# A change to a kernel

A Trainium2 kernel in raw Bass. Each change is traced through the code before it is run; then its result is given, and at the end why.

## The inputs

From the reference program:

~~~python
kernel_name = 'mk_dlrm_tower_d1_rec_r8_86a3d9'
~~~

The reference program's inputs, by name, type and shape:

~~~text
dense_ctx: float32 [2048, 16]
ids: int32 [2048, 27]
tbl_0: float32 [1000, 128]
tbl_1: float32 [125000, 128]
tbl_2: float32 [1000, 128]
tbl_3: float32 [1250, 128]
tbl_4: float32 [12500, 128]
tbl_5: float32 [1250, 128]
tbl_6: float32 [12500, 128]
tbl_7: float32 [1250, 128]
tbl_8: float32 [1250, 128]
tbl_9: float32 [1250, 128]
tbl_10: float32 [12500, 128]
tbl_11: float32 [1000, 128]
tbl_12: float32 [1000, 128]
tbl_13: float32 [1000, 128]
tbl_14: float32 [1250, 128]
tbl_15: float32 [12500, 128]
tbl_16: float32 [1250, 128]
tbl_17: float32 [1000, 128]
tbl_18: float32 [12500, 128]
tbl_19: float32 [1000, 128]
tbl_20: float32 [1000, 128]
tbl_21: float32 [12500, 128]
tbl_22: float32 [1250, 128]
tbl_23: float32 [1250, 128]
tbl_24: float32 [1000, 128]
tbl_25: float32 [1000, 128]
tbl_26: float32 [1000, 128]
W_top1: float32 [3823, 512]
b_top1: float32 [512]
W_top2: float32 [512, 256]
b_top2: float32 [256]
W_top3: float32 [256, 1]
~~~

## The kernel

This version passes the check below.

~~~python
from contextlib import ExitStack
import numpy as np
import concourse.bass as bass
from concourse import mybir
F32 = mybir.dt.float32
F32R = mybir.dt.float32r
ALU = mybir.AluOpType
ACT = mybir.ActivationFunctionType
P = 128
NF = 27
BATCH, DENSE, H1, H2 = 2048, 16, 512, 256
NC = BATCH // P
NPAIR = NF * (NF - 1) // 2
SHIFTS = NPAIR // NF
TAIL = NPAIR + DENSE + 1
KT = -(-TAIL // P)
KLAST = TAIL - (KT - 1) * P
NK = NF + KT
GROUP = 4
NG = -(-NF // GROUP)
FP = 32
Q = P // FP
QUADS = P // (Q * Q)
SLOTS = 18
AHEAD = 6
STAGE = 4
def features(g):
    return range(g * GROUP, min((g + 1) * GROUP, NF))
def mlp_tower(nc, t, out):
    ids = t["ids"].rearrange("(c p) f -> c p f", p=P)
    dense = t["dense_ctx"].rearrange("(c t j) d -> c j t d", t=FP, j=Q)
    with ExitStack() as ctx:
        def sb(name, shape, dt=F32):
            return ctx.enter_context(nc.sbuf_tensor(name, shape, dt))
        def psum(name, shape):
            return ctx.enter_context(nc.psum_tensor(name, shape, F32))
        def sem(name):
            return ctx.enter_context(nc.semaphore(name))
        w1h = sb("w1_high", [P, NK, H1], F32R)
        w1l = sb("w1_low", [P, NK, H1], F32R)
        xs = [sb(f"x_split{i}", [P, 2, P, FP], F32R) for i in range(2)]
        rows = sb("rows", [P, SLOTS, P])
        AW = (NF + SHIFTS) * NF
        arena = sb("arena", [P, AW + 2 * H1])
        w_stage = arena[:, 0:STAGE * H1].rearrange("p (s n) -> p s n", s=STAGE)
        d_feat = arena[:, 0:NF * FP].rearrange("p (g t) -> p g t", t=FP)
        full = arena[:, 0:AW].rearrange("p (g f) -> p g f", f=NF)
        d_samp = arena[:, AW:AW + NF * FP].rearrange("p (g f) -> p g f", f=FP)
        h1 = arena[:, AW:AW + H1]
        h1t = arena[:, AW + H1:AW + 2 * H1].rearrange("p (k b) -> p k b", b=P)
        h2 = arena[:, AW:AW + H2]
        packed = sb("packed", [P, KT * P])
        zh = sb("pairs_high", [P, KT, P], F32R)
        zl = sb("pairs_low", [P, KT, P], F32R)
        w2 = sb("w2", [P, H1 // P, H2])
        b2 = sb("b2", [P, H2])
        w3 = sb("w3", [P, H2])
        ident = sb("ident", [P, P])
        idx = [sb(f"idx{i}", [P, NF], t["ids"].dtype) for i in range(2)]
        y = sb("y", [P, NC])
        yt = sb("y_turned", [NC, P])
        acc = [psum(f"acc{i}", [P, H1]) for i in range(2)]
        xt = psum("x_turned_bank", [P, GROUP, P])
        gram = [psum(f"gram{i}", [P, Q, 2, P]) for i in range(2)]
        misc = psum("misc", [P, H1])
        misc_turn = misc[:, :].rearrange("p (k b) -> p k b", b=P)
        gathered = [sem(f"gathered{s}") for s in range(SLOTS)]
        idx_in = [sem(f"idx_in{i}") for i in range(2)]
        w_in = [sem(f"w_in{s}") for s in range(STAGE)]
        w_high, w_low = sem("w_high"), sem("w_low")
        ident_in, consts_in, cleared = sem("ident_in"), sem("consts_in"), sem("cleared")
        dense_in, slots_freed = sem("dense_in"), sem("slots_freed")
        x_turned, x_high, x_low = sem("x_turned"), sem("x_high"), sem("x_low")
        gram_done, gram_read = sem("gram_done"), sem("gram_read")
        gram_half = sem("gram_half")
        d_turned, full_done, pack_done = sem("d_turned"), sem("full_done"), sem("pack_done")
        pair_turned, pair_high, pair_low = sem("pair_turned"), sem("pair_high"), sem("pair_low")
        acc_done, h1_done = sem("acc_done"), sem("h1_done")
        h1_turned, h1t_done = sem("h1_turned"), sem("h1t_done")
        fc2_done, h2_done, y_done = sem("fc2_done"), sem("h2_done"), sem("y_done")
        y_turned, y_copied, stored = sem("y_turned"), sem("y_copied"), sem("stored")
        CONSTS = 3 * 16
        def slot_of(par, f):
            n = par * NF + f
            return n % SLOTS, n // SLOTS
        USES = 2 * NF // SLOTS
        block = ctx.enter_context(nc.Block())
        @block.sync
        def _(sp):
            def load_ids(m, par, c):
                sp.dma_start(idx[par][:, :], ids[c]).then_inc(idx_in[par], 16)
            def load_dense(c):
                for j in range(Q):
                    sp.dma_start(packed[FP * j:FP * j + FP, NPAIR:NPAIR + DENSE],
                                 dense[c, j]).then_inc(dense_in, 16)
            load_ids(0, 0, 0)
            sp.dma_start(ident[:, :], t["ident"]).then_inc(ident_in, 16)
            load_ids(0, 1, 1)
            for k in range(NK):
                if k >= STAGE:
                    sp.wait_ge(w_low, k - STAGE + 1)
                if k < NF:
                    sp.dma_start(w_stage[:, k % STAGE], t["w1"][k * P:(k + 1) * P]).then_inc(w_in[k % STAGE], 16)
                else:
                    n = P if k < NK - 1 else KLAST
                    a = (k - NF) * P
                    sp.dma_start(w_stage[0:n, k % STAGE], t["w1_tail"][a:a + n]).then_inc(w_in[k % STAGE], 16)
                if k == 4 * GROUP:
                    sp.dma_start(w2[:, :, :], t["W_top2"].rearrange("(k p) n -> p k n", p=P)).then_inc(consts_in, 16)
                    sp.dma_start(b2[:, :], t["b_top2"].to_broadcast([P, H2])).then_inc(consts_in, 16)
                    sp.dma_start(w3[:, :], t["W_top3"].to_broadcast([P, H2])).then_inc(consts_in, 16)
            sp.wait_ge(cleared, 1)
            load_dense(0)
            def chunk(m, par, last=False):
                c = 2 * m + par
                if not last:
                    sp.wait_ge(x_turned, (c + 1) * NF)
                    load_ids(m, par, c + 2)
                if not (last and par == 1):
                    sp.wait_ge(pair_turned, c + 1)
                    load_dense(c + 1)
            with sp.Fori(0, NC // 2 - 1) as m:
                for par in range(2):
                    chunk(m, par)
            for par in range(2):
                chunk(NC // 2 - 1, par, last=True)
            sp.wait_ge(y_copied, 1)
            sp.dma_start(out.rearrange("(c p) o -> c (p o)", p=P), yt[:, :]).then_inc(stored, 16)
            sp.wait_ge(stored, 16)
        @block.gpsimd
        def _(pool):
            def gathers(m, par, first=False):
                pool.wait_ge(idx_in[par], 16 * (m + 1))
                for f in range(NF):
                    slot, _ = slot_of(par, f)
                    n = par * NF + f - SLOTS
                    if n >= 0 or not first:
                        pool.wait_ge(x_turned, m * (2 * NF) + n + 1)
                    if not first:
                        pool.sem_inc(slots_freed, 1)
                    nc.gpsimd.indirect_dma_start(
                        rows[:, slot, :], None, t[f"tbl_{f}"],
                        bass.IndirectOffsetOnAxis(ap=idx[par][:, f:f + 1], axis=0),
                    ).then_inc(gathered[slot], 16)
            for par in range(2):
                gathers(0, par, first=True)
            with pool.Fori(1, NC // 2) as m:
                for par in range(2):
                    gathers(m, par)
        @block.tensor
        def _(pe):
            def turn(m, par, f):
                slot, use = slot_of(par, f)
                pe.wait_ge(gathered[slot], (m * USES + use + 1) * 16)
                if f % GROUP == 0 and not (isinstance(m, int) and m == 0 and par == 0 and f == 0):
                    pe.wait_ge(x_low, (m * 2 + par) * NG + f // GROUP)
                nc.tensor.transpose(xt[:, f % GROUP, :], rows[:, slot, :], ident[:, :]).then_inc(x_turned, 1)
            def turn_group(m, par, g):
                for f in features(g):
                    turn(m, par, f)
            def fc1(m, par, fs, first=False):
                for f in fs:
                    if f == 0 and not first:
                        pe.wait_ge(h1_done, m * 2 + par - 1)
                    if f % GROUP == 0:
                        pe.wait_ge(x_low, (m * 2 + par) * NG + f // GROUP + 1)
                    if first and par == 0:
                        pe.wait_ge(w_low, f + 1)
                    xh, xl = xs[par][:, 0, :, f], xs[par][:, 1, :, f]
                    nc.tensor.matmul(acc[par][:, :], xh, w1h[:, f, :], start=f == 0, stop=False)
                    nc.tensor.matmul(acc[par][:, :], xh, w1l[:, f, :], start=False, stop=False)
                    nc.tensor.matmul(acc[par][:, :], xl, w1h[:, f, :], start=False, stop=False)
            def grams(m, par, q):
                if isinstance(m, int) and m == 0 and par == 0 and q < 2:
                    pe.wait_ge(cleared, 1)
                else:
                    pe.wait_ge(gram_read, (m * 2 + par) * QUADS + q - 1)
                for i in range(Q):
                    s = (q * Q + i) * Q
                    mm = nc.tensor.matmul(gram[q % 2][:, i, :, :], xs[par][:, 0, s:s + Q, :],
                                          xs[par][:, :, s:s + Q, :], start=True, stop=True)
                mm.then_inc(gram_done, 1)
            def turn_pairs(m, par, c):
                pe.wait_ge(pack_done, c + 1)
                pe.wait_ge(dense_in, (c + 1) * (Q * 16))
                if not (isinstance(c, int) and c == 0):
                    pe.wait_ge(h2_done, c)
                for k in range(KT):
                    tr = nc.tensor.transpose(misc_turn[:, k, :], packed[:, k * P:(k + 1) * P], ident[:, :])
                tr.then_inc(pair_turned, 1)
            def fc1_pairs(m, par, c):
                pe.wait_ge(pair_high, c + 1)
                if isinstance(c, int) and c == 0:
                    pe.wait_ge(w_low, NK)
                size = [P] * (KT - 1) + [KLAST]
                for k, n in enumerate(size):
                    nc.tensor.matmul(acc[par][:, :], zh[0:n, k, :], w1h[0:n, NF + k, :], start=False, stop=False)
                    nc.tensor.matmul(acc[par][:, :], zh[0:n, k, :], w1l[0:n, NF + k, :], start=False, stop=False)
                pe.wait_ge(pair_low, c + 1)
                for k, n in enumerate(size):
                    mm = nc.tensor.matmul(acc[par][:, :], zl[0:n, k, :], w1h[0:n, NF + k, :],
                                          start=False, stop=k == KT - 1)
                mm.then_inc(acc_done, 1)
            def turn_h1(c):
                pe.wait_ge(h1_done, c + 1)
                for k in range(H1 // P):
                    tr = nc.tensor.transpose(misc_turn[:, k, :], h1[:, k * P:(k + 1) * P], ident[:, :])
                tr.then_inc(h1_turned, 1)
            def fc2(c):
                pe.wait_ge(h1t_done, c + 1)
                if isinstance(c, int) and c == 0:
                    pe.wait_ge(consts_in, CONSTS)
                for k in range(H1 // P):
                    mm = nc.tensor.matmul(misc[:, 0:H2], h1t[:, k, :], w2[:, k, :], start=k == 0, stop=k == H1 // P - 1)
                mm.then_inc(fc2_done, 1)
            def before(m, par):
                return (m, 0) if par else (m - 1, 1)
            def chunk(m, par, first=False, last=False):
                c = 2 * m + par
                pm, pp = before(m, par)
                for g in range(NG):
                    fs = features(g)
                    turn_group(*((m, par, g + 1) if g + 1 < NG else (m, 1, 0) if par == 0 else (m + 1, 0, 0)))
                    if g == 0 and not first:
                        turn_h1(c - 2)
                    if g < QUADS // 2:
                        grams(pm, pp, 2 * g)
                    if g == 6:
                        fc1_pairs(pm, pp, c - 1)
                    fc1(m, par, fs[:2], first)
                    if g < QUADS // 2:
                        grams(pm, pp, 2 * g + 1)
                    if g == 1 and not first:
                        fc2(c - 2)
                    if g == 5:
                        turn_pairs(pm, pp, c - 1)
                    fc1(m, par, fs[2:], first)
            def first_chunk():
                turn_group(0, 0, 0)
                for g in range(NG):
                    fs, ahead = list(features(g)), list(features(g + 1)) if g + 1 < NG else []
                    for f in ahead[:2]:
                        turn(0, 0, f)
                    fc1(0, 0, fs[:1], first=True)
                    for f in ahead[2:]:
                        turn(0, 0, f)
                    fc1(0, 0, fs[1:], first=True)
                turn_group(0, 1, 0)
            def last_chunk():
                m, c = NC // 2 - 1, NC - 1
                turn_group(m, 1, 1)
                turn_h1(c - 2)
                for q in range(QUADS):
                    grams(m, 0, q)
                    fc1(m, 1, [q])
                    if q == 2:
                        turn_group(m, 1, 2)
                    if q == 4:
                        fc2(c - 2)
                    if q == 5:
                        turn_group(m, 1, 3)
                fc1(m, 1, [8])
                turn_group(m, 1, 4)
                fc1(m, 1, [9, 10])
                turn_group(m, 1, 5)
                fc1(m, 1, [11, 12])
                turn_group(m, 1, 6)
                fc1(m, 1, [13])
                turn_pairs(m, 0, c - 1)
                fc1(m, 1, [14, 15])
                fc1_pairs(m, 0, c - 1)
                grams(m, 1, 0)
                fc1(m, 1, [16])
                grams(m, 1, 1)
                turn_h1(c - 1)
                grams(m, 1, 2)
                fc1(m, 1, [17])
                grams(m, 1, 3)
                grams(m, 1, 4)
                fc2(c - 1)
                grams(m, 1, 5)
                grams(m, 1, 6)
                fc1(m, 1, [18])
                grams(m, 1, 7)
                fc1(m, 1, range(19, NF))
                turn_pairs(m, 1, c)
                fc1_pairs(m, 1, c)
                turn_h1(c)
                fc2(c)
            pe.wait_ge(ident_in, 16)
            first_chunk()
            chunk(0, 1, first=True)
            with pe.Fori(1, NC // 2 - 1) as m:
                for par in range(2):
                    chunk(m, par)
            chunk(NC // 2 - 1, 0)
            last_chunk()
            pe.wait_ge(y_done, NC)
            nc.tensor.transpose(misc[0:NC, 0:P], y[:, :], ident[:, :]).then_inc(y_turned, 1)
        @block.scalar
        def _(act):
            def high(m, par, g):
                n = len(features(g))
                a = g * GROUP
                act.wait_ge(x_turned, (m * 2 + par) * NF + a + n)
                nc.scalar.copy(xs[par][:, 0, :, a:a + n].rearrange("p s f -> p f s"), xt[:, 0:n, :]).then_inc(x_high, 1)
            def w_split(k):
                n = P if k < NK - 1 else KLAST
                act.wait_ge(w_in[k % STAGE], 16 * (k // STAGE + 1))
                nc.scalar.copy(w1h[0:n, k, :], w_stage[0:n, k % STAGE, :]).then_inc(w_high, 1)
            def half_high(c, q):
                act.wait_ge(gram_done, c * QUADS + q + 1)
                if q == 0:
                    if isinstance(c, int) and c == 0:
                        act.wait_ge(w_low, NK)
                    else:
                        act.wait_ge(pack_done, c)
                for j in range(Q):
                    a = FP * j
                    d = d_feat[a:a + FP, :, q * Q:(q + 1) * Q].rearrange("p g t -> p t g")
                    ins = nc.scalar.mul(d, gram[q % 2][a:a + FP, :, 0, a:a + NF], 0.5)
                ins.then_inc(gram_half, 1)
            def pack(c):
                act.wait_ge(full_done, 2 * (c + 1))
                if not (isinstance(c, int) and c == 0):
                    act.wait_ge(pair_turned, c)
                diagonals = bass.AP(full.tensor, full.offset + NF, [list(full.ap[0]), [NF, SHIFTS], [NF + 1, NF]])
                nc.scalar.copy(packed[:, 0:NPAIR].rearrange("p (k f) -> p k f", f=NF), diagonals).then_inc(pack_done, 1)
            def pairs_high(c):
                act.wait_ge(pair_turned, c + 1)
                nc.scalar.copy(zh[:, :, :].rearrange("p k (t j) -> p k j t", j=Q),
                               misc_turn[:, 0:KT, :].rearrange("p k (j t) -> p k j t", j=Q)).then_inc(pair_high, 1)
            def relu1(par, c):
                act.wait_ge(acc_done, c + 1)
                nc.scalar.activation(h1, acc[par][:, :], ACT.Relu).then_inc(h1_done, 1)
            def h1_copy(c):
                act.wait_ge(h1_turned, c + 1)
                nc.scalar.copy(h1t, misc_turn[:, :, :]).then_inc(h1t_done, 1)
            def chunk(m, par, first=False):
                c = 2 * m + par
                for g in range(NG):
                    high(*((m, par, g + 1) if g + 1 < NG else (m, 1, 0) if par == 0 else (m + 1, 0, 0)))
                    if g == 0 and not first:
                        h1_copy(c - 2)
                    if g < QUADS // 2:
                        half_high(c - 1, 2 * g)
                        half_high(c - 1, 2 * g + 1)
                    if g == 4:
                        pack(c - 1)
                    if g == 5:
                        pairs_high(c - 1)
                    if g == 6:
                        relu1(1 - par, c - 1)
            def first_chunk():
                k = 0
                for g in range(NG):
                    for k in range(k, min(g * GROUP + AHEAD, NK)):
                        w_split(k)
                    k = min(g * GROUP + AHEAD, NK)
                    high(0, 0, g)
                high(0, 1, 0)
            def last_chunk():
                m, c = NC // 2 - 1, NC - 1
                high(m, 1, 1)
                h1_copy(c - 2)
                for q in range(QUADS):
                    half_high(c - 1, q)
                    if q == 2:
                        high(m, 1, 2)
                    if q == 5:
                        high(m, 1, 3)
                high(m, 1, 4)
                pack(c - 1)
                high(m, 1, 5)
                high(m, 1, 6)
                pairs_high(c - 1)
                relu1(0, c - 1)
                half_high(c, 0)
                half_high(c, 1)
                h1_copy(c - 1)
                for q in range(2, QUADS):
                    half_high(c, q)
                pack(c)
                pairs_high(c)
                relu1(1, c)
                h1_copy(c)
            first_chunk()
            chunk(0, 1, first=True)
            with act.Fori(1, NC // 2 - 1) as m:
                for par in range(2):
                    chunk(m, par)
            chunk(NC // 2 - 1, 0)
            last_chunk()
        @block.vector
        def _(dve):
            def low(m, par, g):
                n = len(features(g))
                a = g * GROUP
                dve.wait_ge(x_high, (m * 2 + par) * NG + g + 1)
                nc.vector.tensor_tensor(xs[par][:, 1, :, a:a + n].rearrange("p s f -> p f s"), xt[:, 0:n, :],
                                        xs[par][:, 0, :, a:a + n].rearrange("p s f -> p f s").bitcast(F32),
                                        ALU.subtract).then_inc(x_low, 1)
            def w_split(k):
                n = P if k < NK - 1 else KLAST
                dve.wait_ge(w_high, k + 1)
                nc.vector.tensor_tensor(w1l[0:n, k, :], w_stage[0:n, k % STAGE, :], w1h[0:n, k, :].bitcast(F32),
                                        ALU.subtract).then_inc(w_low, 1)
            def add_low(c, q):
                dve.wait_ge(gram_half, c * QUADS + q + 1)
                for j in range(Q):
                    a = FP * j
                    d = d_feat[a:a + FP, :, q * Q:(q + 1) * Q].rearrange("p g t -> p t g")
                    ins = nc.vector.tensor_tensor(d, gram[q % 2][a:a + FP, :, 1, a:a + NF], d, ALU.add)
                ins.then_inc(gram_read, 1)
            def fill_full(c):
                dve.wait_ge(gram_read, (c + 1) * QUADS)
                if not (isinstance(c, int) and c == 0):
                    dve.wait_ge(h2_done, c)
                    dve.wait_ge(y_done, c)
                nc.vector.transpose(d_samp.rearrange("p g f -> p (g f)"), d_feat.rearrange("p g t -> p (g t)")).then_inc(d_turned, 1)
                dve.wait_ge(d_turned, c + 1)
                for a, n in ((0, NF), (NF, SHIFTS)):
                    nc.vector.tensor_tensor(full[:, a:a + n, :], d_samp[:, 0:n, 0:NF],
                                            d_samp[:, 0:NF, 0:n].rearrange("p f g -> p g f"),
                                            ALU.add).then_inc(full_done, 1)
            def pairs_low(c):
                dve.wait_ge(pair_high, c + 1)
                nc.vector.tensor_tensor(zl[:, :, :].rearrange("p k (t j) -> p k j t", j=Q),
                                        misc_turn[:, 0:KT, :].rearrange("p k (j t) -> p k j t", j=Q),
                                        zh[:, :, :].rearrange("p k (t j) -> p k j t", j=Q).bitcast(F32),
                                        ALU.subtract).then_inc(pair_low, 1)
            def result(c):
                dve.wait_ge(fc2_done, c + 1)
                if isinstance(c, int) and c == 0:
                    dve.wait_ge(consts_in, CONSTS)
                nc.vector.tensor_tensor(h2, misc[:, 0:H2], b2[:, :], ALU.add).then_inc(h2_done, 1)
                dve.wait_ge(h2_done, c + 1)
                col = y[:, c:c + 1] if isinstance(c, int) else y[:, bass.ds(c, 1)]
                nc.vector.scalar_tensor_tensor(h2, h2, 0.0, w3[:, :], ALU.max, ALU.mult, accum_out=col).then_inc(y_done, 1)
            def chunk(m, par, first=False):
                c = 2 * m + par
                for g in range(NG):
                    low(*((m, par, g + 1) if g + 1 < NG else (m, 1, 0) if par == 0 else (m + 1, 0, 0)))
                    if g < QUADS // 2:
                        add_low(c - 1, 2 * g)
                        add_low(c - 1, 2 * g + 1)
                    if g == 1 and not first:
                        result(c - 2)
                    if g == 4:
                        fill_full(c - 1)
                    if g == 5:
                        pairs_low(c - 1)
            def first_chunk():
                k = 0
                for g in range(NG):
                    for k in range(k, min(g * GROUP + AHEAD, NK)):
                        w_split(k)
                    k = min(g * GROUP + AHEAD, NK)
                    low(0, 0, g)
                low(0, 1, 0)
            def last_chunk():
                m, c = NC // 2 - 1, NC - 1
                low(m, 1, 1)
                for q in range(QUADS):
                    add_low(c - 1, q)
                    if q == 2:
                        low(m, 1, 2)
                    if q == 4:
                        result(c - 2)
                    if q == 5:
                        low(m, 1, 3)
                low(m, 1, 4)
                fill_full(c - 1)
                low(m, 1, 5)
                low(m, 1, 6)
                pairs_low(c - 1)
                for q in range(QUADS):
                    add_low(c, q)
                    if q == 4:
                        result(c - 1)
                fill_full(c)
                pairs_low(c)
                result(c)
            for x in xs:
                for part in range(2):
                    nc.vector.memset(x[:, part, :, NF:FP].bitcast(F32), 0.0)
            nc.vector.memset(packed[:, NPAIR + DENSE:TAIL], 1.0)
            nc.vector.memset(packed[:, TAIL:], 0.0).then_inc(cleared, 1)
            first_chunk()
            chunk(0, 1, first=True)
            with dve.Fori(1, NC // 2 - 1) as m:
                for par in range(2):
                    chunk(m, par)
            chunk(NC // 2 - 1, 0)
            last_chunk()
            dve.wait_ge(y_turned, 1)
            nc.vector.tensor_copy(yt[:, :], misc[0:NC, 0:P]).then_inc(y_copied, 1)
def kernel(**inputs):
    import numpy as _np
    import concourse.bacc as _bacc
    from concourse import mybir as _mybir
    from concourse.bass_utils import run_bass_kernel_spmd as _run
    nc = _bacc.Bacc("TRN2", target_bir_lowering=False, num_devices=1, dynamic_dma_scratch_size=8192)
    given = {k: _np.ascontiguousarray(v) for k, v in inputs.items()}
    w1 = given.pop("W_top1")
    b1 = given.pop("b_top1")
    at = {}
    for i, j in zip(*_np.triu_indices(NF, k=1)):
        at[int(i), int(j)] = len(at)
    order = [at[min(f, (f + k) % NF), max(f, (f + k) % NF)] for k in range(1, SHIFTS + 1) for f in range(NF)]
    pair_rows = w1[NF * P:NF * P + NPAIR][_np.array(order)]
    given["w1"] = w1[:NF * P]
    given["w1_tail"] = _np.concatenate([pair_rows, w1[NF * P + NPAIR:], b1[None, :]], axis=0)
    given["b_top2"] = given["b_top2"].reshape(1, H2)
    given["W_top3"] = given["W_top3"].reshape(1, H2)
    given["ident"] = _np.eye(P, dtype=_np.float32)
    arrays, tensors = {}, {}
    for name, a in given.items():
        a = _np.ascontiguousarray(a)
        arrays[f"in_{name}_dram"] = a
        tensors[name] = nc.dram_tensor(f"in_{name}_dram", a.shape, _mybir.dt.from_np(a.dtype), kind="ExternalInput").ap()
    out = nc.dram_tensor("out_0_dram", (BATCH, 1), F32, kind="ExternalOutput").ap()
    mlp_tower(nc, tensors, out)
    r = _run(nc, [arrays], core_ids=[0])
    return r.results[0]["out_0_dram"]
~~~

## The check

Each version is built for the chip and then run in the instruction-level simulator with its race detector on. The run must end, and the outputs must be finite and agree with the reference within bounds. A version can fail by a data race, a semaphore race, a deadlock, NaN or inf, wrong values, a read of memory that it has not written, or a refusal by the build. The simulator fills memory that was never written with NaN and refuses most reads of bytes that still belong to an earlier tile.

## Change 1, to the kernel above

~~~diff
--- before.py
+++ after.py
@@ -105,10 +105,9 @@
                     n = P if k < NK - 1 else KLAST
                     a = (k - NF) * P
                     sp.dma_start(w_stage[0:n, k % STAGE], t["w1_tail"][a:a + n]).then_inc(w_in[k % STAGE], 16)
-                if k == 4 * GROUP:
-                    sp.dma_start(w2[:, :, :], t["W_top2"].rearrange("(k p) n -> p k n", p=P)).then_inc(consts_in, 16)
-                    sp.dma_start(b2[:, :], t["b_top2"].to_broadcast([P, H2])).then_inc(consts_in, 16)
-                    sp.dma_start(w3[:, :], t["W_top3"].to_broadcast([P, H2])).then_inc(consts_in, 16)
+            sp.dma_start(w2[:, :, :], t["W_top2"].rearrange("(k p) n -> p k n", p=P)).then_inc(consts_in, 16)
+            sp.dma_start(b2[:, :], t["b_top2"].to_broadcast([P, H2])).then_inc(consts_in, 16)
+            sp.dma_start(w3[:, :], t["W_top3"].to_broadcast([P, H2])).then_inc(consts_in, 16)
             sp.wait_ge(cleared, 1)
             load_dense(0)
             def chunk(m, par, last=False):
@@ -253,19 +252,15 @@
                 for q in range(QUADS):
                     grams(m, 0, q)
                     fc1(m, 1, [q])
-                    if q == 2:
-                        turn_group(m, 1, 2)
+                    if q in (1, 3, 5):
+                        turn_group(m, 1, (q + 3) // 2)
                     if q == 4:
                         fc2(c - 2)
-                    if q == 5:
-                        turn_group(m, 1, 3)
                 fc1(m, 1, [8])
-                turn_group(m, 1, 4)
+                turn_group(m, 1, 5)
                 fc1(m, 1, [9, 10])
-                turn_group(m, 1, 5)
-                fc1(m, 1, [11, 12])
                 turn_group(m, 1, 6)
-                fc1(m, 1, [13])
+                fc1(m, 1, [11, 12, 13])
                 turn_pairs(m, 0, c - 1)
                 fc1(m, 1, [14, 15])
                 fc1_pairs(m, 0, c - 1)
@@ -276,13 +271,15 @@
                 grams(m, 1, 2)
                 fc1(m, 1, [17])
                 grams(m, 1, 3)
+                fc1(m, 1, [18])
                 grams(m, 1, 4)
                 fc2(c - 1)
                 grams(m, 1, 5)
+                fc1(m, 1, [19])
                 grams(m, 1, 6)
-                fc1(m, 1, [18])
+                fc1(m, 1, [20])
                 grams(m, 1, 7)
-                fc1(m, 1, range(19, NF))
+                fc1(m, 1, range(21, NF))
                 turn_pairs(m, 1, c)
                 fc1_pairs(m, 1, c)
                 turn_h1(c)
@@ -365,13 +362,10 @@
                 h1_copy(c - 2)
                 for q in range(QUADS):
                     half_high(c - 1, q)
-                    if q == 2:
-                        high(m, 1, 2)
-                    if q == 5:
-                        high(m, 1, 3)
-                high(m, 1, 4)
+                    if q in (1, 3, 5):
+                        high(m, 1, (q + 3) // 2)
+                high(m, 1, 5)
                 pack(c - 1)
-                high(m, 1, 5)
                 high(m, 1, 6)
                 pairs_high(c - 1)
                 relu1(0, c - 1)
@@ -463,15 +457,12 @@
                 low(m, 1, 1)
                 for q in range(QUADS):
                     add_low(c - 1, q)
-                    if q == 2:
-                        low(m, 1, 2)
+                    if q in (1, 3, 5):
+                        low(m, 1, (q + 3) // 2)
                     if q == 4:
                         result(c - 2)
-                    if q == 5:
-                        low(m, 1, 3)
-                low(m, 1, 4)
+                low(m, 1, 5)
                 fill_full(c - 1)
-                low(m, 1, 5)
                 low(m, 1, 6)
                 pairs_low(c - 1)
                 for q in range(QUADS):
~~~

### Trace

1. The hunks in order.
   - sync: the three constant loads (`w2`, `b2`, `w3`, semaphore `consts_in`) move from k == 16 to after the weight loop.
   - tensor `last_chunk`: `turn_group(m,1,2..4)` now follow q = 1, 3, 5; group 5 comes after `fc1 [8]`, group 6 after `fc1 [9,10]`, then `fc1 [11,12,13]`. Bank `xt`, semaphores `x_turned`, `x_low`.
   - tensor, later: `fc1` 18, 19, 20 are interleaved with grams 3 to 7, and the rest is `range(21, NF)`. Bank `acc[1]`.
   - scalar: `high` 2, 3, 4 follow q = 1, 3, 5; `high(5)` moves before `pack(c-1)`.
   - vector: `low` 2, 3, 4 follow q = 1, 3, 5; `low(5)` moves before `fill_full(c-1)`.

2. Constant loads. NF = 27, TAIL = 351+16+1 = 368, KT = 3, NK = 30. The loop at k = 29 waits `w_low >= 26`; the loads follow. Readers are `fc2(0)`, with `pe.wait_ge(consts_in, CONSTS)`, and `result(0)`, with the same wait of 48. All three DMAs increment `consts_in` by 16, and only the total 48 is waited on, so no partial count is consumed. Does any producer the sync queue needs depend on these loads? `w_low` 26 comes from the vector `first_chunk`, with no use of constants. `fc2(0)` runs when c = 2, in the Fori. The destinations `w2`, `b2`, `w3` are dedicated tensors and not part of `arena`. Closed.

3. Does delaying or advancing `load_dense(0)` matter? It still follows `cleared`. The sync stream gains no new wait. It closes with that.

4. Coverage of `fc1` in the last chunk (c = 15, m = 7). q loop: 0..7; then 8; 9,10; 11,12,13; 14,15; 16; 17; 18; 19; 20; 21..26. Every feature appears once, in order; `start` on f = 0 and `stop` in `fc1_pairs`. Groups: 0 is turned in `chunk(7,0)` at g = 6, 1 at the head, 2, 3, 4 at q = 1, 3, 5 by (1+3)//2 = 2, (3+3)//2 = 3, (5+3)//2 = 4, then 5 and 6. All three engines use the same formula.

5. Is `x_low` met when `fc1` reads? `fc1` waits only where `f % GROUP == 0`: f = 4 waits 15*7+2 = 107, f = 8 waits 108, f = 12 waits 109 and so on. f = 12 sits in `[11,12,13]`; group 3 was turned at q = 3. Features 18, 19 belong to group 4 (16..19), whose wait is at f = 16, value 110. f = 20 belongs to group 5 and waits 111 itself. f = 21..23 follow it; f = 24 waits 112. Closed by those waits.

6. Overwrite of `xt`. `turn_group(7,1,g)` waits `x_low >= 105 + g` at f = 4g, meaning groups 0..g-1 are split. Only that first f waits, and the later ones in the group follow it in queue order. Scalar `high` waits `x_turned` for the whole group, vector `low` waits `x_high`. So `xt` is touched by tensor, then scalar, then vector, then tensor, in a chain; the reordering leaves it intact.

7. Slots in `rows`: the gather waits `x_turned`; earlier turns only free slots sooner. For c = 15 gathers n = 27..53; slot reuse waits `x_turned >= 7*54 + n - 18 + 1`. For f = 26, n = 53: waits 378+36 = 414. At c = 15 group 2 (f = 8..11), n = 35..38, gather waits 378+n-17, up to 399, which is before `x_turned` 405 ends chunk 14. Group 6, f = 24..26: n = 51..53, waits 412..414, that is chunk 15 features 6..8, turned in groups 1 and 2. No cycle.

8. Deadlock check with the grams, q loop of c-1 = 14. PE `grams(7,0,q)` waits `gram_read >= 14*8+q-1 = 111+q`. PE order: turn 1, turn_h1(13), grams 0, fc1 0, grams 1, fc1 1, turn 2, grams 2 (wait 113), fc1 2, grams 3 (114), fc1 3, turn 3, grams 4, fc1 4, fc2(13), grams 5, fc1 5, turn 4, grams 6, 7. ACT: high 1, h1_copy(13), half 0, half 1, high 2, half 2, half 3, high 3, half 4, half 5, high 4, half 6, half 7, high 5. DVE: low 1, add 0, add 1, low 2, add 2, 3, low 3, add 4, result(13), add 5, low 4, add 6, 7, low 5.
   PE turn 2 waits `x_low` 107 = low 1, already first in the vector queue. PE turn 3 needs low 2, after add 1, which needs half 1 and grams 1, all earlier in PE. `fc1 4` waits 107, low 1. Turn 4 needs low 3, after add 3, earlier in PE. DVE `result(13)` waits fc2(13), which PE reaches after grams 4; fc2 needs h1_copy(13), early. PE grams 6 waits 117, meaning add 4 done; grams 5 waits 116, add 3. `result(13)` precedes add 5, and fc2 precedes grams 5 in PE. Good.

9. After the loop: `fc1 [8]` waits low 2. Turn 5 waits 110 = low 4, after add 5: earlier. Turn 6 waits 111 = low 5; DVE low 5 follows add 7, needs high 5, which follows half 7 and turn 5. All are earlier in PE than turn 6. ACT `pack(14)` waits `full_done`; DVE `fill_full(14)` waits `gram_read` 120, h2_done 14 and y_done 14, from `result(13)`. ACT high 6 follows pack, DVE low 6 follows fill_full; PE `fc1 [11,12,13]` needs 109 = low 3, then `turn_pairs` needs pack 15. No direct `x_low` wait on low 6 before `fc1` f = 24. Closed.

10. Aliasing in `arena`: `d_feat` columns 0..863, `full` overwrites 0..1079 (40*27), `d_samp`/`h1`/`h2` from 1080. `fill_full(14)` writes `d_samp` over `h1`: the last `h1` reader, turn_h1(13), was done before fc2(13), and `y_done` 14 covers `h2`. `half_high(15,0)` waits `pack_done` 15. Moving high 5/low 5 touches only `xs[1]` and `xt`.

11. Tail and banks. grams(7,1,q) read `xs[1]` parts for all features: first is after `fc1_pairs(14)`. Does grams(7,1,0) know low 6 is done? It has `gram_read >= 119`, add 6 of chunk 14 only. But `fc1_pairs` waits `pair_low >= 15`, and `pairs_low(14)` comes after low 6 in the vector queue. The written part is therefore finished.
    Interleaved `fc1` 18..20 write `acc[1]`, grams write `gram[]`, fc2 writes `misc`: separate 2 KiB banks, so `first_mm` clears no partial sum. `relu1(0,14)` reads `acc[0]`, a different bank. `grams` 3..7 need add_low(15, 2..6); add 4 is followed by `result(14)`, needing fc2(14), which PE issues after grams 4 and before grams 5. The inserted `fc1 [20]` waits only 111.

12. `turn_h1(14)` waits `h1_done` 15; the added `fc1` entries add no new wait besides 111. `misc` reuse: fc2(13) result is read before `turn_pairs(14)` by `h2_done >= 14`, unchanged.

13. The riskiest new access is turn 4 in the q loop overwriting `xt`, closed by `pe.wait_ge(x_low, ...)` of 109 against low 3, which is queued before it on every engine. The three queues carry the same order, and no cycle or unordered pair was found. The forecast is a pass.

Verdict before the run: it passes the check (chance of passing: 94 in 100).

### Result

The version passed the check.

## Why change 1 passed

A near version failed with a data race:

~~~text
RaceCondition: Single-core race (core 0)
WRITE(w2) without proper synchronization with prior op WRITE(w2) that updates consts_in to 16, but this WRITE only waited on consts_in >= 0. Both are SDMA packets (numbered per (queue, engine) ring, over the whole run, in the order their producers registered them): prior is packets on HWDGE queue of SP (qSPDynamicHW) engines 0,1,2,3,4,5,6,7,8,9,10,11,12,13,14,15 (#4 on engine 0); current is packets on HWDGE queue of SP (qSPDynamicHW) engines 0,1,2,3,4,5,6,7,8,9,10,11,12,13,14,15 (#8 on engine 0): same ring (engine 0), but no packet from #4 up to (not including) #8 carries DMB or WB, and a bit  [cut]
[cut]
~~~

From that version to this one:

~~~diff
--- before.py
+++ after.py
@@ -106,7 +106,7 @@
                     a = (k - NF) * P
                     sp.dma_start(w_stage[0:n, k % STAGE], t["w1_tail"][a:a + n]).then_inc(w_in[k % STAGE], 16)
-                sp.dma_start(w2[:, :, :], t["W_top2"].rearrange("(k p) n -> p k n", p=P)).then_inc(consts_in, 16)
-                sp.dma_start(b2[:, :], t["b_top2"].to_broadcast([P, H2])).then_inc(consts_in, 16)
-                sp.dma_start(w3[:, :], t["W_top3"].to_broadcast([P, H2])).then_inc(consts_in, 16)
+            sp.dma_start(w2[:, :, :], t["W_top2"].rearrange("(k p) n -> p k n", p=P)).then_inc(consts_in, 16)
+            sp.dma_start(b2[:, :], t["b_top2"].to_broadcast([P, H2])).then_inc(consts_in, 16)
+            sp.dma_start(w3[:, :], t["W_top3"].to_broadcast([P, H2])).then_inc(consts_in, 16)
             sp.wait_ge(cleared, 1)
             load_dense(0)
~~~

It holds because `w2`, `b2` and `w3` are each loaded once, outside `for k in range(NK)`. In the near version these three lines stand inside the loop with no condition, so each destination is written 30 times. The message reports "WRITE(w2)" against an earlier "WRITE(w2)" with only "consts_in >= 0" waited. With one packet per DMA on engine 0, #4 and #8 are likely the k = 0 and k = 1 copies: four DMAs apart. Rule, from the message and the Trainium skill's DMA page: one ring does not order two writes, so a completion wait must. One write per tensor needs none.

The readers are the delicate place. `pe.wait_ge(consts_in, CONSTS)` sits under `isinstance(c, int) and c == 0`, but `fc2(c - 2)` first runs for chunk 0 inside `pe.Fori`, where `c` is not an int. That wait is never emitted, and neither is the one in `result`. What likely covers the reads is `load_dense(0)`, issued after the constants, and `pe.wait_ge(dense_in, (c + 1) * (Q * 16))` in `turn_pairs`, 64 for chunk 0. The DMA page says that a semaphore increment lands after every earlier write of its engine; these shapes use all 16. The vector engine inherits this through `fc2_done`.

On a chip. No chip run of this version is shown, and a pass in the simulator leaves that open.

The trace in hindsight. Steps 4 to 9 decided the reordering correctly; the constant loads were closed by a wrong cause. Step 2: "`fc2(0)`, with `pe.wait_ge(consts_in, CONSTS)`", "`result(0)`, with the same wait of 48" and "only the total 48 is waited on" are false: both calls are in a `Fori`, so no wait on `consts_in` is emitted. Step 11: "grams 3..7 need add_low(15, 2..6)" is false: the wait is 119 + q and `add_low(15, q)` brings 121 + q, so they need 1..5. The no-cycle finding survives: `result(14)` needs `fc2(14)`, issued before grams 5. Step 10 leaves out `h1t`, which `d_samp` also overlaps; `h2_done` 14 covers it. The pass settles these orders for the simulator only.

To carry over. When DMA loads move into, out of or along an issue loop, count how often each destination is written. Check also that the reader's wait is really emitted, since a guard on an int index drops it inside a `Fori`.
